# First version of a hand-synchronised DLRM tower: table gathers, pairwise dot products by packed Gram matmuls, and a three-layer MLP in 128-row batch tiles

A Trainium2 kernel in raw Bass, reviewed for correctness before it was run.

## The reference

~~~python
import numpy as np
import jax
import jax.numpy as jnp
def _softmax(x, axis=-1):
    return jax.nn.softmax(x, axis=axis)
def _gelu(x):
    return jax.nn.gelu(x, approximate=True)
def _silu(x):
    return jax.nn.silu(x)
def _sigmoid(x):
    return jax.nn.sigmoid(x)
def _layernorm(x, axis=-1, eps=1e-05):
    m = jnp.mean(x, axis=axis, keepdims=True)
    v = jnp.var(x, axis=axis, keepdims=True)
    return (x - m) / jnp.sqrt(v + eps)
def _scatter_add(tgt, idx, src, axis=0):
    return tgt.at[idx].add(src)
def _segment_sum(src, seg, n):
    return jax.ops.segment_sum(src, seg, n)
kernel_name = 'mk_dlrm_tower_d1_rec_r8_0976c5'
def setup_inputs(seed: int=0):
    np.random.seed(seed)
    _w = jnp.asarray
    def _rec_inputs():
        import jax
        import jax.numpy as jnp
        _tk = jax.random.key(seed)
        dense_ctx = jax.random.normal(jax.random.fold_in(_tk, 190), (512, 16), jnp.float32)
        ids = jnp.stack([jax.random.randint(jax.random.fold_in(_tk, 200 + f), (512,), 0, v, jnp.int32) for f, v in enumerate([125000, 1250, 12500, 1000, 1250, 1250, 1000, 1000, 1000, 1250, 1250, 12500, 1000, 1000, 1250, 1250, 12500, 1000, 1000, 12500, 1250, 1000, 1250, 1250, 1000, 1250, 1000])], axis=1)
        tbl_0 = 0.05 * jax.random.normal(jax.random.fold_in(_tk, 500 + 0), (125000, 128), jnp.float32)
        tbl_1 = 0.05 * jax.random.normal(jax.random.fold_in(_tk, 500 + 1), (1250, 128), jnp.float32)
        tbl_2 = 0.05 * jax.random.normal(jax.random.fold_in(_tk, 500 + 2), (12500, 128), jnp.float32)
        tbl_3 = 0.05 * jax.random.normal(jax.random.fold_in(_tk, 500 + 3), (1000, 128), jnp.float32)
        tbl_4 = 0.05 * jax.random.normal(jax.random.fold_in(_tk, 500 + 4), (1250, 128), jnp.float32)
        tbl_5 = 0.05 * jax.random.normal(jax.random.fold_in(_tk, 500 + 5), (1250, 128), jnp.float32)
        tbl_6 = 0.05 * jax.random.normal(jax.random.fold_in(_tk, 500 + 6), (1000, 128), jnp.float32)
        tbl_7 = 0.05 * jax.random.normal(jax.random.fold_in(_tk, 500 + 7), (1000, 128), jnp.float32)
        tbl_8 = 0.05 * jax.random.normal(jax.random.fold_in(_tk, 500 + 8), (1000, 128), jnp.float32)
        tbl_9 = 0.05 * jax.random.normal(jax.random.fold_in(_tk, 500 + 9), (1250, 128), jnp.float32)
        tbl_10 = 0.05 * jax.random.normal(jax.random.fold_in(_tk, 500 + 10), (1250, 128), jnp.float32)
        tbl_11 = 0.05 * jax.random.normal(jax.random.fold_in(_tk, 500 + 11), (12500, 128), jnp.float32)
        tbl_12 = 0.05 * jax.random.normal(jax.random.fold_in(_tk, 500 + 12), (1000, 128), jnp.float32)
        tbl_13 = 0.05 * jax.random.normal(jax.random.fold_in(_tk, 500 + 13), (1000, 128), jnp.float32)
        tbl_14 = 0.05 * jax.random.normal(jax.random.fold_in(_tk, 500 + 14), (1250, 128), jnp.float32)
        tbl_15 = 0.05 * jax.random.normal(jax.random.fold_in(_tk, 500 + 15), (1250, 128), jnp.float32)
        tbl_16 = 0.05 * jax.random.normal(jax.random.fold_in(_tk, 500 + 16), (12500, 128), jnp.float32)
        tbl_17 = 0.05 * jax.random.normal(jax.random.fold_in(_tk, 500 + 17), (1000, 128), jnp.float32)
        tbl_18 = 0.05 * jax.random.normal(jax.random.fold_in(_tk, 500 + 18), (1000, 128), jnp.float32)
        tbl_19 = 0.05 * jax.random.normal(jax.random.fold_in(_tk, 500 + 19), (12500, 128), jnp.float32)
        tbl_20 = 0.05 * jax.random.normal(jax.random.fold_in(_tk, 500 + 20), (1250, 128), jnp.float32)
        tbl_21 = 0.05 * jax.random.normal(jax.random.fold_in(_tk, 500 + 21), (1000, 128), jnp.float32)
        tbl_22 = 0.05 * jax.random.normal(jax.random.fold_in(_tk, 500 + 22), (1250, 128), jnp.float32)
        tbl_23 = 0.05 * jax.random.normal(jax.random.fold_in(_tk, 500 + 23), (1250, 128), jnp.float32)
        tbl_24 = 0.05 * jax.random.normal(jax.random.fold_in(_tk, 500 + 24), (1000, 128), jnp.float32)
        tbl_25 = 0.05 * jax.random.normal(jax.random.fold_in(_tk, 500 + 25), (1250, 128), jnp.float32)
        tbl_26 = 0.05 * jax.random.normal(jax.random.fold_in(_tk, 500 + 26), (1000, 128), jnp.float32)
        _rk = jax.random.fold_in(_tk, 7)
        W_top1 = 0.0521996 * jax.random.normal(jax.random.fold_in(_tk, 801), (367, 512), jnp.float32)
        W_top2 = 0.0441942 * jax.random.normal(jax.random.fold_in(_tk, 802), (512, 256), jnp.float32)
        W_top3 = 0.0625 * jax.random.normal(jax.random.fold_in(_tk, 803), (256, 1), jnp.float32)
        b_top1 = jnp.zeros((512,), jnp.float32)
        b_top2 = jnp.zeros((256,), jnp.float32)
        return (dense_ctx, ids, tbl_0, tbl_1, tbl_2, tbl_3, tbl_4, tbl_5, tbl_6, tbl_7, tbl_8, tbl_9, tbl_10, tbl_11, tbl_12, tbl_13, tbl_14, tbl_15, tbl_16, tbl_17, tbl_18, tbl_19, tbl_20, tbl_21, tbl_22, tbl_23, tbl_24, tbl_25, tbl_26, W_top1, b_top1, W_top2, b_top2, W_top3)
    dense_ctx, ids, tbl_0, tbl_1, tbl_2, tbl_3, tbl_4, tbl_5, tbl_6, tbl_7, tbl_8, tbl_9, tbl_10, tbl_11, tbl_12, tbl_13, tbl_14, tbl_15, tbl_16, tbl_17, tbl_18, tbl_19, tbl_20, tbl_21, tbl_22, tbl_23, tbl_24, tbl_25, tbl_26, W_top1, b_top1, W_top2, b_top2, W_top3 = _rec_inputs()
    def _L0_rec_setup():
        import jax, jax.numpy as jnp
        import numpy as np
        def _tri_indices(num_feas):
            return np.array([i * num_feas + j for j in range(1, num_feas) for i in range(j)], dtype=np.int32)
        key = jax.random.key(seed)
        batch, num_feas, embed_dim = (2048, 27, 128)
        inputs = jax.random.normal(key, (batch, num_feas, embed_dim), dtype=jnp.float32)
        return {'inputs': inputs, 'num_feas': num_feas}
    _L0_rec_all = _L0_rec_setup()
    _L0_rec_in = {k: v for k, v in _L0_rec_all.items() if k in ()}
    del _L0_rec_all
    return {'dense_ctx': dense_ctx, 'ids': ids, 'tbl_0': tbl_0, 'tbl_1': tbl_1, 'tbl_2': tbl_2, 'tbl_3': tbl_3, 'tbl_4': tbl_4, 'tbl_5': tbl_5, 'tbl_6': tbl_6, 'tbl_7': tbl_7, 'tbl_8': tbl_8, 'tbl_9': tbl_9, 'tbl_10': tbl_10, 'tbl_11': tbl_11, 'tbl_12': tbl_12, 'tbl_13': tbl_13, 'tbl_14': tbl_14, 'tbl_15': tbl_15, 'tbl_16': tbl_16, 'tbl_17': tbl_17, 'tbl_18': tbl_18, 'tbl_19': tbl_19, 'tbl_20': tbl_20, 'tbl_21': tbl_21, 'tbl_22': tbl_22, 'tbl_23': tbl_23, 'tbl_24': tbl_24, 'tbl_25': tbl_25, 'tbl_26': tbl_26, 'W_top1': W_top1, 'b_top1': b_top1, 'W_top2': W_top2, 'b_top2': b_top2, 'W_top3': W_top3}
def reference(dense_ctx, ids, tbl_0, tbl_1, tbl_2, tbl_3, tbl_4, tbl_5, tbl_6, tbl_7, tbl_8, tbl_9, tbl_10, tbl_11, tbl_12, tbl_13, tbl_14, tbl_15, tbl_16, tbl_17, tbl_18, tbl_19, tbl_20, tbl_21, tbl_22, tbl_23, tbl_24, tbl_25, tbl_26, W_top1, b_top1, W_top2, b_top2, W_top3):
    import jax
    import jax.numpy as jnp
    def _L0_rec_ref(inputs, num_feas):
        import jax, jax.numpy as jnp
        import numpy as np
        def _tri_indices(num_feas):
            return np.array([i * num_feas + j for j in range(1, num_feas) for i in range(j)], dtype=np.int32)
        dot = jnp.einsum('bnd,bmd->bnm', inputs, inputs)
        idx = jnp.asarray(_tri_indices(num_feas))
        flat = dot.reshape(inputs.shape[0], num_feas * num_feas)
        return flat[:, idx]
    e = jnp.stack([tbl_0[ids[:, 0]], tbl_1[ids[:, 1]], tbl_2[ids[:, 2]], tbl_3[ids[:, 3]], tbl_4[ids[:, 4]], tbl_5[ids[:, 5]], tbl_6[ids[:, 6]], tbl_7[ids[:, 7]], tbl_8[ids[:, 8]], tbl_9[ids[:, 9]], tbl_10[ids[:, 10]], tbl_11[ids[:, 11]], tbl_12[ids[:, 12]], tbl_13[ids[:, 13]], tbl_14[ids[:, 14]], tbl_15[ids[:, 15]], tbl_16[ids[:, 16]], tbl_17[ids[:, 17]], tbl_18[ids[:, 18]], tbl_19[ids[:, 19]], tbl_20[ids[:, 20]], tbl_21[ids[:, 21]], tbl_22[ids[:, 22]], tbl_23[ids[:, 23]], tbl_24[ids[:, 24]], tbl_25[ids[:, 25]], tbl_26[ids[:, 26]]], axis=1)
    z = _L0_rec_ref(e, 27)
    z = z.reshape(z.shape[0], -1)
    h = jnp.concatenate([z, dense_ctx], axis=1)
    h = jnp.maximum(h @ W_top1 + b_top1, 0.0)
    h = jnp.maximum(h @ W_top2 + b_top2, 0.0)
    y = h @ W_top3
    return y
_drawn_inputs = setup_inputs
def setup_inputs(seed=0):
    import zlib
    import numpy as np
    out = dict(_drawn_inputs(seed))
    spreads = {'b_top1': (0.0, 0.1), 'b_top2': (0.0, 0.1)}
    factors = {}
    for name, (base, spread) in spreads.items():
        noise = np.random.default_rng([zlib.crc32(name.encode()), seed]).standard_normal(out[name].shape)
        drawn = base * np.exp(spread * noise) if base else spread * noise
        out[name] = jnp.asarray(drawn.astype(out[name].dtype))
    for name, factor in factors.items():
        out[name] = (out[name] * factor).astype(out[name].dtype)
    return out
~~~

## The kernel

A first version; none has passed the check yet.

The kernel gathers 27 embedding rows per sample and transposes them on TensorE. Each matmul then forms the Gram matrices of four samples at once, and only the diagonal blocks are kept. Block transposes on VectorE put the batch back on partitions, and one diagonal access pattern over a ring-extended buffer packs the 351 pairs, with W_top1's rows permuted on the host to match. The first bias rides on a column of ones. The MLP of tile t-1 is interleaved with the transposes of tile t, and explicit semaphores order the five engines.

~~~python
import concourse.bass as bass
from concourse import mybir
from contextlib import ExitStack
TABLES = 27
DIM = 128
BATCH = 512
DENSE = 16
H1 = 512
H2 = 256
PAIRS = TABLES * (TABLES - 1) // 2
def pair_rows():
    order = []
    for k in range(1, (TABLES - 1) // 2 + 1):
        for i in range(TABLES):
            a, b = sorted((i, (i + k) % TABLES))
            order.append(b * (b - 1) // 2 + a)
    return order
def dlrm_tower(nc, dense_ctx, ids, tables, W1, b1, W2, b2, W3, out):
    fp32 = mybir.dt.float32
    i32 = mybir.dt.int32
    ALU = mybir.AluOpType
    ACT = mybir.ActivationFunctionType
    P = 128
    TILES = BATCH // P
    SLOT = 32
    J = P // SLOT
    GRAMS = P // J
    GROUP = 4
    GROUPS = [list(range(f, min(f + GROUP, TABLES))) for f in range(0, TABLES, GROUP)]
    NG = len(GROUPS)
    N_DVE = (NG + 1) // 2
    N_ACT = NG // 2
    PER_BANK = 4
    PER_ROUND = 2 * PER_BANK
    ROUNDS = GRAMS // PER_ROUND
    RING = (TABLES - 1) // 2
    GW = J * TABLES
    KC = (PAIRS + DENSE + 1 + P - 1) // P
    KLAST = PAIRS + DENSE + 1 - (KC - 1) * P
    U1, U2 = H1 // P, H2 // P
    ctx = ExitStack()
    with ctx:
        def sb(name, shape, dt=fp32):
            return ctx.enter_context(nc.sbuf_tensor(name, shape, dt))
        def ps(name, shape):
            return ctx.enter_context(nc.psum_tensor(name, shape, fp32))
        def sem(name):
            return ctx.enter_context(nc.semaphore(name))
        idx = sb("idx", [P, TILES, TABLES], i32)
        rows = sb("rows", [P, TILES, TABLES, DIM])
        cols = sb("cols", [P, BATCH, SLOT])
        ident = sb("ident", [P, P])
        ones = sb("ones", [P, P])
        gram = sb("gram", [P, 2, TABLES, GRAMS])
        turned = sb("turned", [P, 2, TABLES + RING, SLOT])
        feat = sb("feat", [P, TILES, KC * P])
        featT = sb("featT", [P, KC, P])
        w1 = sb("w1", [P, KC, H1])
        w2 = sb("w2", [P, U1, H2])
        w3 = sb("w3", [P, U2])
        b2c = sb("b2c", [P, U2])
        h1 = sb("h1", [P, U1, P])
        h2 = sb("h2", [P, U2, P])
        y = sb("y", [1, BATCH])
        psT = [ps(f"psT{i}", [P, GROUP, P]) for i in range(2)]
        psG = [ps(f"psG{i}", [P, 2, 512]) for i in range(2)]
        psA = ps("psA", [P, 512])
        psH = ps("psH", [P, U1, P])
        psZ = psA[:, 0:KC * P].rearrange("p (c b) -> p c b", c=KC)
        psH2 = psA[:, 0:H2].rearrange("p (c b) -> p c b", c=U2)
        psY = psA[0:1, H2:H2 + P]
        ids_in = sem("ids_in")
        dense_in = sem("dense_in")
        w1_in = sem("w1_in")
        w2_in = sem("w2_in")
        gathered = [sem(f"gathered{g}") for g in range(NG)]
        ones_set = sem("ones_set")
        ident_set = sem("ident_set")
        pads_set = sem("pads_set")
        group_turned = sem("group_turned")
        group_kept_dve = sem("group_kept_dve")
        group_kept_act = sem("group_kept_act")
        gram_done = sem("gram_done")
        gram_kept_dve = sem("gram_kept_dve")
        gram_kept_act = sem("gram_kept_act")
        blocks_turned = sem("blocks_turned")
        pairs_packed = sem("pairs_packed")
        feat_turned = sem("feat_turned")
        feat_kept = sem("feat_kept")
        h1_done = sem("h1_done")
        h1_kept = sem("h1_kept")
        h2_done = sem("h2_done")
        h2_kept = sem("h2_kept")
        y_done = sem("y_done")
        y_kept = sem("y_kept")
        y_out = sem("y_out")
        block = ctx.enter_context(nc.Block())
        def cols_of(t, g, n):
            b = t * P + g * J
            return cols[:, b:b + J, 0:n]
        @block.sync
        def _(sp):
            sp.dma_start(idx[:, :, :], ids.rearrange("(t p) f -> p t f", p=P)).then_inc(ids_in, 16)
            sp.dma_start(feat[:, :, PAIRS:PAIRS + DENSE],
                         dense_ctx.rearrange("(t p) f -> p t f", p=P)).then_inc(dense_in, 16)
            sp.dma_start(w1[:, 0:KC - 1, :],
                         W1[0:(KC - 1) * P, :].rearrange("(c p) n -> p c n", p=P)).then_inc(w1_in, 16)
            sp.dma_start(w1[0:KLAST - 1, KC - 1, :], W1[(KC - 1) * P:PAIRS + DENSE, :]).then_inc(w1_in, 16)
            sp.dma_start(w1[KLAST - 1:KLAST, KC - 1, :], b1).then_inc(w1_in, 16)
            sp.dma_start(w2[:, :, :], W2.rearrange("(c p) n -> p c n", p=P)).then_inc(w2_in, 16)
            sp.dma_start(w3[:, :], W3).then_inc(w2_in, 16)
            sp.dma_start(b2c[:, :], b2).then_inc(w2_in, 16)
            sp.wait_ge(y_kept, TILES)
            sp.dma_start(out, y[0:1, :]).then_inc(y_out, 16)
            sp.wait_ge(y_out, 16)
        @block.gpsimd
        def _(pool):
            nc.gpsimd.memset(ones[:, :], 1.0).then_inc(ones_set, 1)
            pool.wait_ge(ones_set, 1)
            nc.gpsimd.affine_select(out=ident[:, :], in_=ones[:, :], compare_op=ALU.is_equal, fill=0.0,
                                    base=0, pattern=[[-1, P]], channel_multiplier=1).then_inc(ident_set, 1)
            pool.wait_ge(ids_in, 16)
            for t in range(TILES):
                for g, group in enumerate(GROUPS):
                    if t > 0:
                        pool.wait_ge(gathered[g], 16 * len(group) * t)
                    for f in group:
                        pool.indirect_dma_start(rows[:, t, f, :], None, tables[f],
                                                bass.IndirectOffsetOnAxis(ap=idx[:, t, f:f + 1], axis=0)
                                                ).then_inc(gathered[g], 16)
        @block.tensor
        def _(pe):
            def turn_group(t, g):
                group = GROUPS[g]
                pe.wait_ge(gathered[g], 16 * len(group) * (t + 1))
                if g % 2 == 0 and t * N_DVE + g // 2 > 0:
                    pe.wait_ge(group_kept_dve, t * N_DVE + g // 2)
                if g % 2 == 1 and t * N_ACT + g // 2 > 0:
                    pe.wait_ge(group_kept_act, t * N_ACT + g // 2)
                for i, f in enumerate(group):
                    last = nc.tensor.transpose(psT[g % 2][:, i, :], rows[:, t, f, :], ident[:, :])
                last.then_inc(group_turned, 1)
            def grams(t):
                pe.wait_ge(group_kept_dve, N_DVE * (t + 1))
                pe.wait_ge(group_kept_act, N_ACT * (t + 1))
                for r in range(ROUNDS):
                    n = ROUNDS * t + r
                    if n >= 2:
                        pe.wait_ge(gram_kept_dve, n - 1)
                        pe.wait_ge(gram_kept_act, n - 1)
                    for s in range(PER_ROUND):
                        g = r * PER_ROUND + s
                        o = s % PER_BANK * GW
                        last = nc.tensor.matmul(psG[n % 2][:, s // PER_BANK, o:o + GW], cols_of(t, g, SLOT).rearrange("p j n -> p (j n)"),
                                                cols_of(t, g, TABLES), start=True, stop=True)
                    last.then_inc(gram_done, 1)
            def turn_feat(t):
                pe.wait_ge(pairs_packed, t + 1)
                if t > 0:
                    pe.wait_ge(y_kept, t)
                for c in range(KC):
                    last = nc.tensor.transpose(psZ[:, c, :], feat[:, t, c * P:(c + 1) * P], ident[:, :])
                last.then_inc(feat_turned, 1)
            def layer1(t):
                pe.wait_ge(feat_kept, t + 1)
                if t > 0:
                    pe.wait_ge(h1_kept, t)
                for u in range(U1):
                    for c in range(KC):
                        k = P if c < KC - 1 else KLAST
                        last = nc.tensor.matmul(psH[:, u, :], w1[0:k, c, u * P:(u + 1) * P], featT[0:k, c, :],
                                                start=(c == 0), stop=(c == KC - 1))
                last.then_inc(h1_done, 1)
            def layer2(t):
                pe.wait_ge(h1_kept, t + 1)
                for u in range(U2):
                    for c in range(U1):
                        last = nc.tensor.matmul(psH2[:, u, :], w2[:, c, u * P:(u + 1) * P], h1[:, c, :],
                                                start=(c == 0), stop=(c == U1 - 1))
                last.then_inc(h2_done, 1)
            def layer3(t):
                pe.wait_ge(h2_kept, t + 1)
                for c in range(U2):
                    last = nc.tensor.matmul(psY, w3[:, c:c + 1], h2[:, c, :], start=(c == 0), stop=(c == U2 - 1))
                last.then_inc(y_done, 1)
            pe.wait_ge(ident_set, 1)
            for t in range(TILES):
                turn_group(t, 0)
                turn_group(t, 1)
                if t == 0:
                    pe.wait_ge(pads_set, 1)
                    pe.wait_ge(dense_in, 16)
                if t > 0:
                    turn_feat(t - 1)
                turn_group(t, 2)
                if t == 1:
                    pe.wait_ge(w1_in, 48)
                    pe.wait_ge(w2_in, 48)
                if t > 0:
                    layer1(t - 1)
                turn_group(t, 3)
                if t > 0:
                    layer2(t - 1)
                turn_group(t, 4)
                if t > 0:
                    layer3(t - 1)
                for g in range(5, NG):
                    turn_group(t, g)
                grams(t)
            turn_feat(TILES - 1)
            layer1(TILES - 1)
            layer2(TILES - 1)
            layer3(TILES - 1)
        def group_cols(t, g):
            group = GROUPS[g]
            return cols[:, t * P:(t + 1) * P, group[0]:group[0] + len(group)]
        def group_ps(g):
            return psT[g % 2][:, 0:len(GROUPS[g]), :].rearrange("p f b -> p b f")
        def gram_block(n, j):
            return psG[n % 2][j * SLOT:(j + 1) * SLOT, :, 0:PER_BANK * GW].rearrange(
                "p a (g j m) -> p a g j m", g=PER_BANK, j=J)[:, :, :, j, :].rearrange("p a g m -> p m a g")
        def gram_dst(t, r, j):
            return gram[j * SLOT:(j + 1) * SLOT, t % 2, :, r * PER_ROUND:(r + 1) * PER_ROUND].rearrange(
                "p m (a g) -> p m a g", a=2)
        @block.vector
        def _(dve):
            nc.vector.memset(cols[:, :, TABLES:SLOT], 0.0)
            nc.vector.memset(feat[:, :, PAIRS + DENSE:PAIRS + DENSE + 1], 1.0)
            nc.vector.memset(feat[:, :, PAIRS + DENSE + 1:KC * P], 0.0).then_inc(pads_set, 1)
            def keep_group(t, g):
                dve.wait_ge(group_turned, t * NG + g + 1)
                nc.vector.tensor_copy(group_cols(t, g), group_ps(g)).then_inc(group_kept_dve, 1)
            def keep_grams(t):
                for r in range(ROUNDS):
                    n = ROUNDS * t + r
                    dve.wait_ge(gram_done, n + 1)
                    for j in (2, 3):
                        last = nc.vector.tensor_copy(gram_dst(t, r, j), gram_block(n, j))
                    last.then_inc(gram_kept_dve, 1)
            def turn_blocks(t):
                dve.wait_ge(gram_kept_dve, ROUNDS * (t + 1))
                dve.wait_ge(gram_kept_act, ROUNDS * (t + 1))
                if t >= 2:
                    dve.wait_ge(pairs_packed, t - 1)
                nc.vector.transpose(turned[:, t % 2, 0:TABLES, :].rearrange("p m n -> p (m n)"),
                                    gram[:, t % 2, :, :].rearrange("p m g -> p (m g)"))
                nc.vector.transpose(turned[:, t % 2, TABLES:TABLES + RING, :].rearrange("p m n -> p (m n)"),
                                    gram[:, t % 2, 0:RING, :].rearrange("p m g -> p (m g)")
                                    ).then_inc(blocks_turned, 1)
            def keep_feat(t):
                dve.wait_ge(feat_turned, t + 1)
                if t > 0:
                    dve.wait_ge(h1_done, t)
                nc.vector.tensor_copy(featT[:, :, :], psZ).then_inc(feat_kept, 1)
            def keep_y(t):
                dve.wait_ge(y_done, t + 1)
                nc.vector.tensor_copy(y[0:1, t * P:(t + 1) * P], psY).then_inc(y_kept, 1)
            for t in range(TILES):
                keep_group(t, 0)
                if t > 0:
                    keep_feat(t - 1)
                keep_group(t, 2)
                keep_group(t, 4)
                if t > 0:
                    keep_y(t - 1)
                keep_group(t, 6)
                keep_grams(t)
                turn_blocks(t)
            keep_feat(TILES - 1)
            keep_y(TILES - 1)
        @block.scalar
        def _(act):
            def keep_group(t, g):
                act.wait_ge(group_turned, t * NG + g + 1)
                nc.scalar.copy(group_cols(t, g), group_ps(g)).then_inc(group_kept_act, 1)
            def keep_grams(t):
                if t >= 2:
                    act.wait_ge(blocks_turned, t - 1)
                for r in range(ROUNDS):
                    n = ROUNDS * t + r
                    act.wait_ge(gram_done, n + 1)
                    for j in (0, 1):
                        last = nc.scalar.copy(gram_dst(t, r, j), gram_block(n, j))
                    last.then_inc(gram_kept_act, 1)
            def pack_pairs(t):
                act.wait_ge(blocks_turned, t + 1)
                ring = turned[:, t % 2, :, :].rearrange("p m n -> p (m n)")
                src = bass.AP(ring.tensor, ring.offset + SLOT, [ring.ap[0], [SLOT, RING], [SLOT + 1, TABLES]])
                nc.scalar.copy(feat[:, t, 0:PAIRS].rearrange("p (k i) -> p k i", k=RING), src
                               ).then_inc(pairs_packed, 1)
            def keep_h1(t):
                act.wait_ge(h1_done, t + 1)
                if t > 0:
                    act.wait_ge(h2_done, t)
                nc.scalar.activation(h1[:, :, :], psH[:, :, :], ACT.Relu).then_inc(h1_kept, 1)
            def keep_h2(t):
                act.wait_ge(h2_done, t + 1)
                if t > 0:
                    act.wait_ge(y_done, t)
                for u in range(U2):
                    last = nc.scalar.activation(h2[:, u, :], psH2[:, u, :], ACT.Relu, bias=b2c[:, u:u + 1])
                last.then_inc(h2_kept, 1)
            for t in range(TILES):
                if t > 0:
                    pack_pairs(t - 1)
                keep_group(t, 1)
                if t > 0:
                    keep_h1(t - 1)
                keep_group(t, 3)
                if t == 1:
                    act.wait_ge(w2_in, 48)
                if t > 0:
                    keep_h2(t - 1)
                keep_group(t, 5)
                keep_grams(t)
            pack_pairs(TILES - 1)
            keep_h1(TILES - 1)
            keep_h2(TILES - 1)
def kernel(**inputs):
    import numpy as np
    import concourse.bacc as bacc
    from concourse.bass_utils import run_bass_kernel_spmd
    nc = bacc.Bacc("TRN2", target_bir_lowering=False, num_devices=1)
    arrays = {}
    def given(name, a):
        arrays[name] = np.ascontiguousarray(a)
        return nc.dram_tensor(name, arrays[name].shape, mybir.dt.from_np(arrays[name].dtype),
                              kind="ExternalInput").ap()
    w = np.asarray(inputs["W_top1"])
    w = np.concatenate([w[np.array(pair_rows())], w[PAIRS:]], axis=0)
    ids = np.asarray(inputs["ids"]).reshape(-1, 4, 32, TABLES).transpose(0, 2, 1, 3).reshape(BATCH, TABLES)
    args = [given("dense_dram", inputs["dense_ctx"]), given("ids_dram", ids),
            [given(f"table{f}_dram", inputs[f"tbl_{f}"]) for f in range(TABLES)],
            given("w1_dram", w), given("b1_dram", np.asarray(inputs["b_top1"]).reshape(1, H1)),
            given("w2_dram", inputs["W_top2"]),
            given("b2_dram", np.asarray(inputs["b_top2"]).reshape(H2 // 128, 128).T),
            given("w3_dram", np.asarray(inputs["W_top3"]).reshape(H2 // 128, 128).T)]
    out = nc.dram_tensor("y_dram", (1, BATCH), mybir.dt.float32, kind="ExternalOutput").ap()
    dlrm_tower(nc, *args[:3], args[3], args[4], args[5], args[6], args[7], out)
    r = run_bass_kernel_spmd(nc, [arrays], core_ids=[0])
    return r.results[0]["y_dram"].reshape(BATCH, 1)
~~~

## The check

The check is the build for the chip, then a run in the instruction-level simulator with its race detector on. The run must end, and the outputs must be finite and agree with the reference within bounds. The ways it can end:

A. it passes
B. a data race: two accesses to the same memory (SBUF, PSUM or DRAM) that nothing orders, a PSUM bank conflict among them
C. a semaphore race: a wait that different increments can meet, or an increment or clear that is not ordered with a wait and can change what the wait sees
D. deadlock or hang: instructions wait on each other for ever, whether the build finds the cycle, the simulator stops, or the run times out
E. NaN or inf turns up in an output or on the way
F. wrong values: finite, but they differ from the reference by more than the check allows
G. a read of memory that was never written or still holds another tile's data, or an access out of bounds
H. the build refuses the kernel: no space, an operand or instruction that the hardware rules do not allow, or a check of the builder such as low-precision accumulation
I. the chip stops the program with an error

## The review, before the run

**Space.** SBUF comes to about 162,500 bytes per partition, mostly `cols` (65,536) and `rows` (55,296), so it fits. PSUM is exactly eight banks: `psT` 2, `psG` 4, `psA` 1, `psH` 1.

**psA, shared by psZ, psH2 and psY.**
- `turn_feat(t)` waits `y_kept >= t`. The earlier `layer3(t-1)` already waited for `h2_kept`, so both previous readers are done.
- `layer2(t)` follows `h1_kept >= t+1`, which implies `feat_kept >= t+1`, so VectorE has left psZ.
- `layer3(t)` waits `h2_kept >= t+1` before writing psY.
- Each `start=True` clears written-bits over the whole bank, but no other accumulation is open there. In `layer1` and `layer2` the `u` groups run one after another. Safe.

**psT.** Seven groups per tile give VectorE four (even) and ScalarE three (odd). The waits `t * N_DVE + g // 2` and `t * N_ACT + g // 2` count exactly the earlier users of that bank, including g=6 followed by the next tile's g=0. Safe.

**psG.**
- Round n waits for n-1 keeps from each reader, which covers round n-2 in the same buffer.
- ScalarE and VectorE read the same two banks together. ScalarE takes partitions 0–63 (`for j in (0, 1)`) and VectorE 64–127. The Trainium skill (PSUM — Partial Sum Buffer) puts collisions at bank × 32-partition quadrant, so these reads are legal. A detector working per bank would object.

**SBUF reuse.**
- `rows` and `cols` have separate space per tile, and the zero pads of `cols` are covered by `pads_set`.
- For `gram`, `grams(t)` follows `turn_feat(t-1)`, hence `pairs_packed >= t` and `blocks_turned >= t`. Both writers are therefore behind the old readers.
- `turned` waits `pairs_packed >= t-1`.
- `featT`, `h1` and `h2` wait on `h1_done`, `h2_done` and `y_done` of the previous tile.
- VectorE reading its own `gram` writes waits `gram_kept_dve >= 4(t+1)`. GpSimd waits `ones_set` before `affine_select`.
- The dense DMA writes `feat` columns 351–366, the memsets write 367 and 368–383, and the packing writes 0–350. They are disjoint, and all are waited for before the transposes.

**DMA semaphores.** `w1_in` and `w2_in` each receive three DMAs and are waited at the full 48. `gathered[g]` is waited at 16·len·(t+1), and GpSimd reissues a group only when the previous tile's total has arrived. No partial count can satisfy a wait.

**Deadlock.** In tile 1, ScalarE packs tile 0 after `blocks_turned` 1, which depends only on tile 0. PE's g2 needs VectorE's g0. `layer1` needs `keep_feat`, g3 needs ScalarE's g1, `layer2` needs `keep_h1`, and `layer3` needs `keep_h2`, which follows ScalarE's g3. Each wait points to work already issued, and the tail has the same order.

**Layout.**
- The host puts sample j·32+g at row g·4+j, so matmul g holds four samples in 32-column slots. Output row j·32+n, column j·27+m is G[n,m].
- `gram_block` and `gram_dst` both have shape [32, 27, 2, 4], and a·4+g is the matmul's position in its round.
- The Trainium skill (VectorE: DVE Perf Modes) describes the transpose as independent 32×32 blocks, so `turned[j*32+g, m, n]` has the batch in natural order, matching `dense_ctx`.
- The packing offset 32+32k'+33i reads m=i+k, n=i with k=k'+1. Its largest value is 1274 of 1280, and slots 27–39 repeat 0–12. `pair_rows` uses b(b-1)/2+a, the reference's order.
- W1 has 351+16+1=368 rows, so `KLAST` is 112 and the bias lands on row 111 of chunk 2, opposite feature 367.

**Uninitialised reads.** Only `psG` columns 0–431 are read, and four matmuls of 108 columns write them. `gram`, `turned` and the `feat` padding are written in full.

**Numerics.** Everything is fp32, values are small, and there is no division.

**Least trust.** The builder's shape rules deserve the least trust. The Gram matmul has a two-dimensional output of 108 columns, while its moving operand `cols_of(t, g, TABLES)` is [128, 4, 27]. The element counts agree, but a strict shape check would refuse it. The 864-column VectorE transpose comes next, then the two engines sharing the psG banks.

Chances: A 0.75, B 0.07, C 0.01, D 0.02, E 0.01, F 0.04, G 0.02, H 0.07, I 0.01.

Forecast: A

## The result

The version passed the check.

## Why

The run ended, the detector raised nothing and the outputs agreed. No run with a part left out is shown, so every slip below is reasoned from the code and marked not run.

**Two PSUM rings.** Each tile has seven groups. VectorE copies g = 0, 2, 4, 6 and ScalarE copies g = 1, 3, 5. Before g = 0 of the next tile, PE waits `t * N_DVE + g // 2`, which is 4t and so includes the copy of g = 6. Before g = 1 it waits 3t, which includes g = 5. For `psG`, round n waits `n - 1` on both reader semaphores, so round n-2 in the same buffer has been kept by both. One less before g = 2 of tile 0, or before round 2, could let TensorE write a bank still being read (not run). At g = 0 and g = 1 of the next tile it would not, since `grams` of the previous tile has already waited for the same 4t and 3t copies.

**Two readers of one psG bank.** ScalarE takes `for j in (0, 1)` and VectorE `for j in (2, 3)`, which is partitions 0–63 against 64–127. They share banks but no quadrant, and the check accepted it.

**psA.** psZ covers columns 0–383, psH2 0–255 and psY 256–383, all in one bank. `pe.wait_ge(h2_kept, t + 1)` keeps `layer3` from writing psY while ScalarE reads psH2. `pe.wait_ge(h1_kept, t + 1)` implies that `feat_kept` has been reached, so VectorE has left psZ. Dropping the `h2_kept` wait would also let `layer3` read `h2` before it is written (not run).

**Gather counts.** `rows` has its own space per tile, so `pool.wait_ge(gathered[g], 16 * len(group) * t)` protects the count. For a group of four, tile 0 is waited at 64. Without the pool wait, increments from tile 1's gathers could help reach 64 while a tile 0 row was still missing (not run).

**Redundant waits.** Several waits repeat an order that engine program order already gives. In `turn_feat(t)`, `y_kept` is one. `grams(t)` has already waited for the copy of g = 6, and VectorE issues that after `keep_y(t - 1)`. Likewise `h2_done` in `keep_h1(t)` follows from `h1_done`, because PE issues `layer2(t - 1)` before `layer1(t)`. Whether the detector would accept the kernel without them is not run.

**Numbers.** The host stores sample 32j+g at row 4g+j. Matmul g therefore holds samples g, 32+g, 64+g and 96+g. The 32×32 transposes leave each sample on partition 32j+g, its natural place beside `dense_ctx`. Leaving `ids` in natural order would pair features with other samples' dense values (not run).

The packing reads slot m = 1+k'+i with n = i. The largest slot is 1+12+26 = 39, and `turned` has 27+13 = 40. Slots 27–39 copy slots 0–12, which gives the modulo in `pair_rows`.

Feature 367 is column 111 of chunk 2. It is set to 1.0 and meets `b1` at row `KLAST - 1` = 111. A `KLAST` of 111 in the matmul would drop the bias (not run).

**Not settled.** The pass does not show the error margin, nor which single waits are indispensable. It also does not show how the builder compares the 108-column output with the [128, 4, 27] operand beyond accepting them.

## On a chip

No chip run is shown. The Trainium skill (PSUM — Partial Sum Buffer) reports that different engines working in different quadrants of one bank ran clean on trn2, which supports the split of `psG`. Several steps put one increment on the last of a few instructions of one engine, as `last.then_inc(gram_kept_dve, 1)` does, and so rely on the earlier ones having completed too; a simulator pass leaves that timing to the chip.

## The review in hindsight

The forecast was right. The deciding step was counting real values: four and three copies per tile for `psT`, n-1 keeps for `psG`, the largest packing offset of 1274 against 1280, and feature 367 against weight row 111. These closed races, bounds and values with lines of code.

The place it trusted least, the 108-column output beside a [128, 4, 27] moving operand, was accepted by the builder. Its other two doubts, the 864-column transpose and two engines reading one `psG` bank, were also accepted.

There are two real gaps. It never discussed steps where several instructions share one increment, among them the three memsets behind `pads_set`, the two transposes behind `blocks_turned`, and the two activations behind `h2_kept`. It took the last completion to cover the earlier ones without saying so.

"Each wait points to work already issued" is also too loose, because the engines issue independently. The sound argument is that each wait leads back along program order without returning to itself, and its tile 1 trace does this for the waits it names.

## What to carry to other kernels

In a hand-synchronised kernel, count the increments each reader makes per trip and check the wait at the wrap from the last group of one trip to the first of the next. When several DMAs raise one semaphore, check that the next trip's DMAs cannot start before the previous total is reached, even where each trip has its own buffer. When two engines read one PSUM bank together, check that they stay in different 32-partition quadrants. When the host permutes inputs or weights, follow one sample and one pair index through every layout to the row they must meet.
